# A change to a kernel

A Trainium2 kernel in raw Bass. Each change is traced through the code before it is run; then its result is given, and at the end why.

## The inputs

From the reference program:

~~~python
kernel_name = 'mk_recurrent_d4_jaxref_r8_c09f49'
~~~

The reference program's inputs, by name, type and shape:

~~~text
L0_attn_x: float32 [2, 1024, 128]
L0_attn_W_x: float32 [128, 96]
L0_attn_W_dt: float32 [64, 128]
L0_attn_b_dt: float32 [128]
L0_attn_A_log: float32 [128, 16]
L0_attn_D: float32 [128]
L0_attn_W_out: float32 [128, 128]
L0_attn_b_out: float32 [128]
L0_ffn_expert_tokens: float32 [8, 128]
L0_ffn_W1: float32 [8, 128, 512]
L0_ffn_b1: float32 [8, 512]
L0_ffn_W2: float32 [8, 512, 512]
L0_ffn_b2: float32 [8, 512]
L0_ffn_W3: float32 [8, 512, 128]
L0_ffn_b3: float32 [8, 128]
L1_attn_mask: bool [256, 256]
L1_attn_Wq: float32 [128, 128]
L1_attn_Wk: float32 [128, 128]
L1_attn_Wv: float32 [128, 128]
L1_attn_Wout: float32 [128, 128]
L1_ffn_gate_w: float32 [8, 128]
L1_ffn_w1: float32 [8, 128, 256]
L1_ffn_w2: float32 [8, 256, 128]
L1_ffn_w3: float32 [8, 128, 256]
L2_attn_Wq: float32 [128, 128]
L2_attn_bq: float32 [128]
L2_attn_Wv: float32 [128, 128]
L2_attn_bv: float32 [128]
L2_attn_anomaly_matrix: float32 [128, 128]
L2_ffn_router_w: float32 [16, 128]
L2_ffn_router_bias: float32 [16]
L2_ffn_up_proj: float32 [16, 128, 64]
L2_ffn_gate_proj: float32 [16, 128, 64]
L2_ffn_down_proj: float32 [16, 64, 128]
L2_ffn_sh_gate: float32 [128, 128]
L2_ffn_sh_up: float32 [128, 128]
L2_ffn_sh_down: float32 [128, 128]
L3_attn_time_maa_x: float32 [128]
L3_attn_time_maa_w: float32 [128]
L3_attn_time_maa_k: float32 [128]
L3_attn_time_maa_v: float32 [128]
L3_attn_time_maa_r: float32 [128]
L3_attn_time_maa_g: float32 [128]
L3_attn_time_maa_w1: float32 [128, 160]
L3_attn_time_maa_w2: float32 [5, 32, 128]
L3_attn_time_decay: float32 [128]
L3_attn_time_decay_w1: float32 [128, 64]
L3_attn_time_decay_w2: float32 [64, 128]
L3_attn_time_faaaa: float32 [2, 64]
L3_attn_Wr: float32 [128, 128]
L3_attn_Wk: float32 [128, 128]
L3_attn_Wv: float32 [128, 128]
L3_attn_Wg: float32 [128, 128]
L3_attn_Wo: float32 [128, 128]
L3_attn_ln_w: float32 [128]
L3_attn_ln_b: float32 [128]
L3_ffn_ln1_g: float32 [128]
L3_ffn_ln1_b: float32 [128]
L3_ffn_ln2_g: float32 [128]
L3_ffn_ln2_b: float32 [128]
L3_ffn_wq: float32 [128, 128]
L3_ffn_bq: float32 [128]
L3_ffn_wk: float32 [128, 128]
L3_ffn_bk: float32 [128]
L3_ffn_wv: float32 [128, 128]
L3_ffn_bv: float32 [128]
L3_ffn_wo: float32 [128, 128]
L3_ffn_bo: float32 [128]
L3_ffn_gate_w: float32 [128, 8]
L3_ffn_gate_b: float32 [8]
L3_ffn_w1: float32 [8, 128, 512]
L3_ffn_b1: float32 [8, 512]
L3_ffn_w2: float32 [8, 512, 128]
L3_ffn_b2: float32 [8, 128]
~~~

## The kernel

This version passes the check below. Parts that the changes do not touch are left out, as marked.

~~~python
# ... lines 1 to 4 stand in the diff
ALU = mybir.AluOpType
# ... lines 6 to 11 stand in the diff
BATCH, SEQ = 2, 1024
TOK = BATCH * SEQ
# ... lines 14 to 20 stand in the diff
WC = 16
NWC = TOK // WC
class Layout:
    def __init__(self, parts):
        self.at, self.width = {}, 0
        for name, p, n in parts:
            self.at[name] = (self.width, p, n)
# ... lines 28 to 41 left out
CONSTS = Layout([
    ("ident", 128, 128), ("ones", 128, 128), ("mean", 128, 128), ("head_ones", 128, 128), ("head_mean", 128, 128),
    ("iota", 128, 16), ("even", 128, 1), ("odd", 128, 1), ("eps_1e5", 128, 1), ("eps_scan", 128, 1),
    ("eps_wkv", 128, 1), ("start", 128, 16), ("zero", 128, 1),
])
class Kit:
# ... lines 48 to 57 stand in the diff
    def c(self, name):
        a, p, n = CONSTS.at[name]
        return self.consts[0:p, a:a + n]
    def bank(self, b):
        return self.psum[:, b, :]
class Stage:
    def __init__(self, kit, name):
        self.kit, self.name, self.stack, self.sems = kit, name, ExitStack(), []
# ... lines 66 to 71 left out
    def block(self):
        return self.stack.enter_context(self.kit.nc.Block())
# ... lines 74 to 81 left out
class Arrivals:
    def __init__(self, nc, ctx):
        def sems(name, n):
            return [ctx.enter_context(nc.semaphore(f"{name}{r}")) for r in range(n)]
        self.small, self.sel = sems("small_loaded", 1)[0], sems("sel_loaded", 1)[0]
        self.heads = [sems("heads1_stored", 2), sems("heads3_stored", 2)]
        self.experts = [sems("experts0_loaded", 2), sems("experts1_loaded", 1), sems("experts2_loaded", 1),
                        sems("experts3_loaded", E3_RING)]
def load_inputs(kit, arrivals, x_dram, small_dram, consts_dram, sel_dram, x, sel_slot):
    with Stage(kit, "load") as st:
        x_loaded, consts_loaded = st.sem("x_loaded"), st.sem("consts_loaded")
        block = st.block()
        @block.sync
        def _(sp):
            sp.dma_start(kit.slot(x), x_dram).then_inc(x_loaded, 16)
            sp.dma_start(kit.small[:, :], small_dram).then_inc(arrivals.small, 16)
            sp.dma_start(flat_slots(kit, sel_slot, 3)[0:96, 0:40 * P], sel_dram).then_inc(arrivals.sel, 16)
            sp.wait_ge(x_loaded, 16)
        @block.scalar
        def _(act):
            act.dma_start(kit.consts[:, :], consts_dram).then_inc(consts_loaded, 16)
            act.wait_ge(consts_loaded, 16)
def await_small(kit, arrivals):
    with Stage(kit, "small") as st:
        block = st.block()
        @block.sync
        def _(sp):
            sp.wait_ge(arrivals.small, 16)
def cast_selectors(kit, arrivals, sel_slot):
    with Stage(kit, "sel") as st:
        block = st.block()
        @block.vector
        def _(dve):
            dve.wait_ge(arrivals.sel, 16)
            nc = kit.nc
            nc.vector.tensor_copy(kit.sel[:, :, :].rearrange("p a b -> p (a b)"), flat_slots(kit, sel_slot, 3)[0:96, 0:40 * P])
def start_experts(kit, name, sources, cols, landed):
    with Stage(kit, name) as st:
        block = st.block()
        @block.sync
        def _(sp):
            for r, source in enumerate(sources):
                sp.dma_start(kit.experts[:, r * cols:(r + 1) * cols], source).then_inc(landed[r], 16)
def store_output(kit, out_dram, x, stored):
    with Stage(kit, "store") as st:
        block = st.block()
        @block.sync
        def _(sp):
            sp.dma_start(out_dram, kit.slot(x)).then_inc(stored, 16)
            sp.wait_ge(stored, 16)
def layer_norm(kit, name, src, dst, square, stat, gamma=None, beta=None):
    nc = kit.nc
    with Stage(kit, name) as st:
# ... lines 135 to 140 left out
        block = st.block()
        @block.tensor
        def _(pe):
            for c in range(NC):
                nc.tensor.matmul(kit.bank(c), kit.c("mean"), kit.chunk(src, c), start=True, stop=True).then_inc(mean_ready, 1)
            for j in range(NT):
                pe.wait_ge(squared, j // 4 + 1)
                last = nc.tensor.matmul(kit.psum[:, 4, j:j + 1], kit.slot(square)[:, j * P:(j + 1) * P],
# ... lines 149 to 152 left out
                nc.tensor.matmul(kit.bank(c), kit.c("ones"), kit.chunk(square, c), start=True, stop=True).then_inc(bcast_ready, 1)
# ... lines 154 to 174 left out
        def _(act):
            for c in range(NC):
                act.wait_ge(centered, c + 1)
                nc.scalar.activation(kit.chunk(square, c), kit.chunk(dst, c), ACT.Square).then_inc(squared, 1)
            act.wait_ge(var_ready, 1)
            nc.scalar.activation(std, kit.psum[:, 4, 0:NT], ACT.Sqrt, bias=kit.c("eps_1e5")).then_inc(std_ready, 1)
def project(kit, name, jobs, fills=()):
    nc = kit.nc
    with Stage(kit, name) as st:
        product, by_act, by_dve, filled = map(st.sem, ("product", "by_act", "by_dve", "filled"))
        block = st.block()
        steps = [(job, c) for job in jobs for c in range(NC)]
        by_dve_alone = len(jobs) == 1 and jobs[0][4] is not None
        @block.gpsimd
        def _(pool):
            for i, (memory, value) in enumerate(fills):
                if i >= 1:
                    pool.wait_ge(filled, i)
                nc.gpsimd.memset(memory, value).then_inc(filled, 1)
        @block.tensor
        def _(pe):
            for i, ((dst, w, src, bias, plus), c) in enumerate(steps):
                if i >= 8:
                    pe.wait_ge(by_act if i % 2 == 0 else by_dve, (i - 8) // 2 + 1)
                nc.tensor.matmul(kit.bank(i % 8), kit.w(w), kit.chunk(src, c), start=True, stop=True).then_inc(product, 1)
        @block.scalar
        def _(act):
            for i, ((dst, w, src, bias, plus), c) in enumerate(steps):
                if i % 2 == 0 and not by_dve_alone:
                    act.wait_ge(product, i + 1)
                    nc.scalar.activation(kit.chunk(dst, c), kit.bank(i % 8), ACT.Identity,
                                         bias=kit.w(bias) if bias else 0.0).then_inc(by_act, 1)
# ... lines 207 to 223 left out
        neg_abs, exped, logged, own, a_exp = map(st.sem, ("neg_abs", "exped", "logged", "own", "a_exp"))
        block = st.block()
        bc = kit.slot(rows)[0:32, :]
        @block.tensor
        def _(pe):
            for c in range(NC):
                nc.tensor.matmul(kit.bank(c)[0:64], kit.w("W_x")[:, 0:64], kit.chunk(xn, c), start=True, stop=True).then_inc(proj, 1)
            for c in range(NC):
                nc.tensor.matmul(kit.bank(4 + c)[0:32], kit.w("W_x")[:, 64:96], kit.chunk(xn, c), start=True, stop=True).then_inc(proj, 1)
            for c in range(NC):
                pe.wait_ge(low_ready, c + 1)
                nc.tensor.matmul(kit.bank(c), kit.w("W_dt"), kit.chunk(low, c)[0:64], start=True, stop=True).then_inc(z_ready, 1)
# ... lines 236 to 272 left out
    index_f, first, second = field(528, 8), field(656, experts), field(912, experts)
# ... lines 274 to 278 left out
    part = [padded[:, :, 32 * s:32 * s + experts] for s in range(3)]
    part_bf16 = field(1472, experts).bitcast(BF16)[:, :, 0:experts]
    rest = field(1728, experts)
# ... lines 282 to 284 left out
        logits, exp_in, exp_out, own = map(st.sem, ("logits", "exp_in", "exp_out", "own"))
        padded_ready, weights_ready, turned = map(st.sem, ("padded", "weights", "turned"))
        block = st.block()
        @block.gpsimd
        def _(pool):
            nc.gpsimd.memset(padded, 0.0).then_inc(padded_ready, 1)
# ... lines 291 to 375 left out
        block = st.block()
        @block.tensor
        def _(pe):
            for i, m in enumerate(matrices):
                if i >= 2:
                    pe.wait_ge(by_act if i % 2 == 0 else by_dve, i // 2)
                for c in range(NC):
                    last = nc.tensor.matmul(kit.bank(4 * (i % 2) + c), kit.sel[0:96, m, :], parts[:, c * CH:(c + 1) * CH],
                                            start=True, stop=True)
                last.then_inc(spread_ready, 1)
        @block.scalar
        def _(act):
            for i in range(0, len(matrices), 2):
                act.wait_ge(spread_ready, i + 1)
                nc.scalar.activation(outs[i], kit.psum[:, 0:4, :].rearrange("p a b -> p (a b)"),
                                     ACT.Copy).then_inc(by_act, 1)
        @block.vector
        def _(dve):
            for i in range(1, len(matrices), 2):
                dve.wait_ge(spread_ready, i + 1)
                nc.vector.tensor_copy(outs[i], kit.psum[:, 4:8, :].rearrange("p a b -> p (a b)")).then_inc(by_dve, 1)
def merge(kit, name, x, s, tmp, g=None):
    nc = kit.nc
    with Stage(kit, name) as st:
        gated, own = map(st.sem, ("gated", "own"))
        block = st.block()
        @block.scalar
        def _(act):
            for c in range(NC):
                nc.scalar.activation(kit.chunk(tmp, c), kit.bank(4 + c) if g is None else kit.chunk(g, c), ACT.Silu).then_inc(gated, 1)
        @block.vector
        def _(dve):
            for c in range(NC):
                dve.wait_ge(gated, c + 1)
                nc.vector.tensor_tensor(kit.chunk(tmp, c), kit.chunk(tmp, c), kit.chunk(s, c), ALU.mult).then_inc(own, 1)
                dve.wait_ge(own, c + 1)
                nc.vector.tensor_tensor(kit.chunk(x, c), kit.chunk(x, c), kit.chunk(tmp, c), ALU.add)
HID = 512
HB = HID // P
E0_COLS = HID + HB * HID + HB * P
N_EXP0 = 8
def experts_and_scan(kit, dram, landed, xn, weights, acc, h1, h2, delta, rows, stacked, rest, du, suffix, y, halves):
    nc = kit.nc
    steps = [(e, c) for e in range(N_EXP0) for c in range(NC)]
# ... lines 420 to 423 left out
    w3 = [kit.experts[:, (b + 1) * E0_COLS - HB * P:(b + 1) * E0_COLS].rearrange("p (k n) -> p k n", n=P) for b in range(2)]
# ... lines 425 to 427 left out
    decay, inv, work, scan, tmp = halves
    n_bc = 2 * NSTATE
    bc, rest = kit.slot(rows)[0:n_bc], kit.slot(rest)[0:n_bc]
# ... lines 431 to 433 left out
    with Stage(kit, "e0") as st:
        hidden, gelu_done, expert_out, taken, own = map(st.sem, ("hidden", "gelu", "expert_out", "taken", "own"))
        b_spread, c_spread, decay_ready, log_ready, inv_ready = map(st.sem, ("b", "c", "decay", "log", "inv"))
        high_ready, rest_ready, middle_ready, low_ready, du_ready, prepared = map(st.sem, ("high", "rest", "middle", "low", "du", "prepared"))
        b_used, decayed, scanned, c_used, weighted, y_ready = map(st.sem, ("b_used", "decayed", "scanned", "c_used", "weighted", "y"))
        block = st.block()
        @block.sync
        def _(sp):
            for e in range(2, N_EXP0):
                sp.wait_ge(expert_out, NC * (e - 1))
                sp.dma_start(kit.experts[:, (e % 2) * E0_COLS:(e % 2 + 1) * E0_COLS], dram[e]).then_inc(landed[e % 2], 16)
        @block.tensor
        def _(pe):
# ... lines 447 to 466 left out
            def third(i):
# ... lines 468 to 471 left out
                for k in range(HB):
                    last = nc.tensor.matmul(kit.bank(4 + i % 2), w3[e % 2][:, k, :], kit.chunk(h2[i % 2], k), start=k == 0, stop=k == HB - 1)
                last.then_inc(expert_out, 1)
            def spread_row(i, row, done):
                for c in range(2):
                    at = i % 2 * SEQ + c * CH
                    last = nc.tensor.matmul(kit.bank(6 + c), kit.sel[0:96, row, :], parts[:, at:at + CH], start=True, stop=True)
# ... lines 479 to 541 left out
        def _(dve):
            def scan_step(i):
                at = i % 2 * SEQ
# ... lines 545 to 550 left out
                nc.vector.tensor_tensor(work, work, decay, ALU.mult).then_inc(decayed, 1)
                dve.wait_ge(decayed, i + 1)
                nc.vector.tensor_tensor_scan(scan, kit.c("ones")[:, 0:1].broadcast_to([P, SEQ]), work, 0.0,
                                             ALU.mult, ALU.add).then_inc(scanned, 1)
                dve.wait_ge(scanned, i + 1)
                dve.wait_ge(c_spread, i + 1)
                nc.vector.tensor_tensor(work, scan, spread_banks, ALU.mult).then_inc(c_used, 1)
            def gate(i):
# ... lines 559 to 563 left out
                nc.vector.scalar_tensor_tensor(out, kit.bank(4 + i % 2), kit.w("e_b3")[:, e:e + 1],
                                               weights[e][:, c * CH:(c + 1) * CH], ALU.add, ALU.mult).then_inc(taken, 1)
                if e > 0:
                    dve.wait_ge(taken, i + 1)
                    nc.vector.tensor_tensor(kit.chunk(acc, c), kit.chunk(acc, c), gated, ALU.add).then_inc(own, 1)
            for b, t in enumerate(sequences):
                dve.wait_ge(high_ready, b + 1)
                nc.vector.tensor_tensor(rest[:, t], bc[:, t], parts[0:n_bc, t], ALU.subtract).then_inc(rest_ready, 1)
# ... lines 572 to 576 left out
            for b, t in enumerate(sequences):
                dve.wait_ge(middle_ready, b + 1)
                nc.vector.tensor_tensor(parts[2 * n_bc:3 * n_bc, t], rest[:, t], middle[:, t], ALU.subtract).then_inc(low_ready, 1)
            dve.wait_ge(middle_ready, 2 * BATCH)
            nc.vector.tensor_tensor(kit.slot(du), kit.slot(delta), kit.slot(xn), ALU.mult).then_inc(du_ready, 1)
            nc.vector.tensor_scalar(kit.slot(y), kit.slot(xn), kit.w("D"), None, ALU.mult).then_inc(prepared, 1)
# ... lines 583 to 590 left out
        def _(pool):
            for i in range(n_steps):
                at = i % 2 * SEQ
                pool.wait_ge(c_used, i + 1)
                pool.wait_ge(inv_ready, i + 1)
                if i == 0:
                    pool.wait_ge(prepared, 1)
                if i >= 1:
                    pool.wait_ge(y_ready, i)
# ... lines 600 to 656 stand in the diff
    n_tiles = KT * n_heads
    n_units = 2 * n_tiles
    AHEAD = 2 * KT
    LAG = 2
    STACKED_AHEAD = 4
# ... lines 662 to 682 stand in the diff
        block = st.block()
        def wide_a(n):
            return kit.psum[:, 2 * (n % 2):2 * (n % 2) + 2, :].rearrange("p a b -> p (a b)")
        def bank_b(u):
            return kit.bank(4 + u % 2)
        def weigh(pe, m):
            i, t = m // KT, m % KT
            b, h = heads[i]
            pe.wait_ge(exped, 2 * (m + 1))
            if t == 0 and i >= 2:
                pe.wait_ge(evacuated, i - 1)
            for j in range(4):
                last = nc.tensor.matmul(kit.bank(6 + i % 2)[32 * j:32 * j + 2 * DH, 0:QC], v[:, KT * b + t, h, :],
                                        probs[:, (2 * m + j // 2) % RING, j % 2 * QC:(j % 2 + 1) * QC],
                                        start=t == 0, stop=t == KT - 1)
            last.then_inc(summed, 1)
        def take(act, i):
            act.wait_ge(summed, KT * (i + 1))
            if i >= 2:
                act.wait_ge(stored[i % 2], 16 * (i // 2))
            nc.scalar.activation(evac[:, i % 2], kit.bank(6 + i % 2)[:, 0:QC], ACT.Copy).then_inc(evacuated, 1)
        @block.tensor
# ... lines 705 to 728 stand in the diff
                if m >= 0:
                    turned_scores(2 * m)
                if n < n_tiles:
                    wide_scores(n)
                if m >= 0:
                    turned_scores(2 * m + 1)
                if m >= LAG:
                    weigh(pe, m - LAG)
            for m in range(n_tiles - LAG, n_tiles):
                weigh(pe, m)
        @block.gpsimd
        def _(pool):
# ... lines 741 to 759 stand in the diff
                store(pool, i)
        @block.vector
        def _(dve):
            def turn(i):
                dve.wait_ge(max_split, i + 1)
                if i >= 2:
                    dve.wait_ge(max_placed[(i - 2) % 4], 16 * 4 * ((i - 2) // 4 + 1))
                nc.vector.transpose(turned[:, i % 2], max_parts[:, i % 2]).then_inc(max_turned, 1)
            def invert(s):
# ... lines 769 to 775 stand in the diff
                dve.wait_ge(spread_back[s], 16)
                normal = kit.slot(out)[rows, b * SEQ:(b + 1) * SEQ]
                nc.vector.tensor_tensor(normal, normal, den[rows, b * SEQ:(b + 1) * SEQ], ALU.mult)
            nc.vector.memset(squares, 0.0)
            nc.vector.memset(kit.psum[:, 6:8, :], 0.0).then_inc(zeroed, 1)
            for i in range(n_heads):
                if i >= 2:
                    dve.wait_ge(max_split, i - 1)
                for t in range(KT):
# ... lines 785 to 790 left out
                    dve.wait_ge(scores_a, KT * i + t + 1)
                    nc.vector.tensor_reduce(neg_max[:, i % 2, t:t + 1], wide_a(KT * i + t), AX.X, ALU.max, negate=True).then_inc(maxed, 1)
# ... lines 793 to 796 left out
                divide(s)
        @block.sync
        def _(sp):
            def stack(i):
# ... lines 801 to 825 stand in the diff
                sp.dma_start(den[DH * first:DH * end, b * SEQ:(b + 1) * SEQ],
                             inv_dram[HEADS * b + first:HEADS * b + end].unsqueeze(1).broadcast_to([end - first, DH, SEQ])).then_inc(spread_back[s], 16)
            for i in range(STACKED_AHEAD):
# ... lines 829 to 835 stand in the diff
                    stack(i + STACKED_AHEAD)
                if i == HEADS + 4:
                    gather(0)
                if i == HEADS + 6:
# ... lines 840 to 848 left out
        def _(act):
            for u in range(n_units):
                act.wait_ge(scores_b, u + 1)
                if u >= RING:
                    act.wait_ge(summed, (u - RING) // 2 + 1)
                nc.scalar.activation(probs[:, u % RING, :], bank_b(u), ACT.Exp, scale=scale).then_inc(exped, 1)
# ... lines 855 to 857 left out
E1_HID = 256
E1_COLS = 3 * E1_HID
def experts_swiglu(kit, name, landed, xn, weights, blocks, up, gate, down, gates, acts):
    nc = kit.nc
    steps = [(m, c) for m in range(blocks) for c in range(NC)]
    with Stage(kit, name) as st:
        product, silu_done, gated, weighted = map(st.sem, ("product", "silu", "gated", "weighted"))
        block = st.block()
# ... lines 866 to 868 left out
        def _(pe):
            pe.wait_ge(landed, 16)
            for i in range(len(steps) + 2):
                if i < len(steps):
# ... lines 873 to 876 left out
                    nc.tensor.matmul(kit.bank(2 * (i % 2) + 1), weight(up(m)), kit.chunk(xn, c), start=True,
                                     stop=True).then_inc(product, 1)
# ... lines 879 to 887 left out
        def _(act):
            for i, (m, c) in enumerate(steps):
                act.wait_ge(product, i + 1)
                if i >= 4:
                    act.wait_ge(gated, i - 2)
                nc.scalar.activation(kit.chunk(gates, i % 4), kit.bank(2 * (i % 2)), ACT.Silu).then_inc(silu_done, 1)
# ... lines 894 to 903 left out
def norm_attention(kit, name, xn, out, square, scaled, q, tq, values, probs, turned, result):
    nc = kit.nc
    norm, inv, row_scale = (kit.scratch[:, a:a + NT] for a in (0, 16, 32))
    neg_max, row_sum, inv_sum = (kit.scratch[:, a:a + NT] for a in (48, 64, 80))
    diag = kit.slot(square).rearrange("p (j q) -> p j q", q=P)
    with Stage(kit, name + "_rows") as st:
        squared, sum_ready, norm_ready, diag_ready, bcast_ready, own = map(st.sem, ("squared", "sum", "norm", "diag", "bcast", "own"))
        block = st.block()
        @block.tensor
        def _(pe):
            for j in range(NT):
                pe.wait_ge(squared, j // 4 + 1)
                last = nc.tensor.matmul(kit.psum[:, 4, j:j + 1], kit.slot(square)[:, j * P:(j + 1) * P],
# ... lines 917 to 920 left out
                nc.tensor.matmul(kit.bank(c), kit.c("ones"), kit.chunk(square, c), start=True, stop=True).then_inc(bcast_ready, 1)
        @block.scalar
        def _(act):
            for c in range(NC):
                nc.scalar.activation(kit.chunk(square, c), kit.chunk(xn, c), ACT.Square).then_inc(squared, 1)
            act.wait_ge(sum_ready, 1)
            nc.scalar.activation(norm, kit.psum[:, 4, 0:NT], ACT.Sqrt).then_inc(norm_ready, 1)
# ... lines 928 to 946 left out
    with Stage(kit, name + "_v") as st:
        v_ready = st.sem("v")
        block = st.block()
        @block.tensor
        def _(pe):
            for j in range(NT):
                nc.tensor.matmul(kit.bank(j // 4)[:, (j % 4) * P:(j % 4 + 1) * P], kit.slot(scaled)[:, j * P:(j + 1) * P],
                                 kit.w("v2"), start=True, stop=True).then_inc(v_ready, 1)
        @block.vector
        def _(dve):
            for g in range(4):
                dve.wait_ge(v_ready, 4 * g + 4)
                nc.vector.tensor_tensor(v[:, 4 * g:4 * g + 4, :], kit.bank(g).rearrange("p (j n) -> p j n", n=P),
                                        kit.w("bv2").unsqueeze(1).broadcast_to([P, 4, P]), ALU.add)
    with Stage(kit, name) as st:
        scores, maxed, bias_ready, exped, p_turned = map(st.sem, ("scores", "maxed", "bias", "exped", "p_turned"))
        pt_copied, ctx_ready, ctx_scaled, ctx_turned, copied, own = map(st.sem, ("pt", "ctx", "ctx_scaled", "ctx_turned", "copied", "own"))
        block = st.block()
# ... lines 965 to 1038 left out
        own, mix_ready, tanh_ready = map(st.sem, ("own", "mix", "tanh"))
        m_ready, m_used = st.sem("m"), st.sem("m_used")
        block = st.block()
# ... lines 1042 to 1075 left out
        def _(act):
            for n in range(2 * NC):
                m, c = (P if n < NC else 32), n % NC
                act.wait_ge(mix_ready, n + 1)
                nc.scalar.activation(kit.chunk(mix + n // NC, c)[0:m], kit.bank(c)[0:m], ACT.Tanh).then_inc(tanh_ready, 1)
    with Stage(kit, name + "_decay") as st:
        low, tanh_done, full, exp_done = map(st.sem, ("low", "tanh", "full", "exp"))
        block = st.block()
        @block.tensor
        def _(pe):
            for c in range(NC):
                nc.tensor.matmul(kit.bank(c)[0:64], kit.w("decay_w1"), kit.chunk(w, c), start=True, stop=True).then_inc(low, 1)
            for c in range(NC):
                pe.wait_ge(tanh_done, c + 1)
                nc.tensor.matmul(kit.bank(4 + c), kit.w("decay_w2"), kit.chunk(t1, c)[0:64], start=True, stop=True).then_inc(full, 1)
# ... lines 1091 to 1102 left out
def wkv(kit, name, r, kk, v_in, v, w, y, rd, t0, t1, head_decay, tail_decay, key_even, key_odd, v_tok, states):
# ... lines 1104 to 1108 left out
    PER = NWC // NC
    with Stage(kit, name + "_near") as st:
        pair, spread_ready, used, own = map(st.sem, ("pair", "spread", "used", "own"))
        added = st.sem("added")
        block = st.block()
        @block.vector
        def _(dve):
# ... lines 1116 to 1120 left out
            def produce(d):
                T = ring[d % 4]
# ... lines 1123 to 1135 left out
            for d in range(WC):
# ... lines 1137 to 1141 left out
                T = ring[d % 4]
# ... lines 1143 to 1145 left out
        def _(pool):
            for d in range(WC):
                T = ring[d % 4]
# ... lines 1149 to 1155 left out
        def _(pe):
            for d in range(WC):
                n = WC - d
                T = ring[d % 4]
# ... lines 1160 to 1172 left out
        own, turned, turned_used, v_ready, keys_ready = map(st.sem, ("own", "turned", "turned_used", "v", "keys"))
        block = st.block()
# ... lines 1175 to 1200 left out
        def _(pe):
            for j in range(NT):
                nc.tensor.matmul(kit.bank(4 + j // 4)[:, (j % 4) * P:(j % 4 + 1) * P], kit.slot(v_in)[:, j * P:(j + 1) * P],
                                 kit.w("Wv"), start=True, stop=True).then_inc(v_ready, 1)
            pe.wait_ge(keys_ready, 1)
            for j in range(NT):
                nc.tensor.transpose(kit.bank(j // 4)[:, (j % 4) * P:(j % 4 + 1) * P], kit.slot(kk)[:, j * P:(j + 1) * P],
                                    kit.c("ident")).then_inc(turned, 1)
        @block.scalar
        def _(act):
            for g in range(4):
                act.wait_ge(v_ready, 4 * g + 4)
                nc.scalar.activation(vt[:, 4 * g:4 * g + 4, :], kit.bank(4 + g).rearrange("p (j n) -> p j n", n=P), ACT.Copy)
# ... lines 1214 to 1218 left out
        block = st.block()
# ... lines 1220 to 1271 left out
def group_norm(kit, name, y, square, stat, g):
    nc = kit.nc
    with Stage(kit, name) as st:
        mean_ready, centered, squared, var_ready, std_ready, own = map(st.sem, ("mean", "centered", "squared", "var", "std", "own"))
        silu_done = st.sem("silu")
        block = st.block()
        @block.tensor
        def _(pe):
            for c in range(NC):
                nc.tensor.matmul(kit.bank(c), kit.c("head_mean"), kit.chunk(y, c), start=True, stop=True).then_inc(mean_ready, 1)
            for c in range(NC):
                pe.wait_ge(squared, c + 1)
                nc.tensor.matmul(kit.bank(4 + c), kit.c("head_mean"), kit.chunk(square, c), start=True, stop=True).then_inc(var_ready, 1)
# ... lines 1285 to 1312 left out
def experts_relu(kit, name, dram, landed, xn, weights, rows, hidden_slots):
    nc = kit.nc
    n_exp = 8
    steps = [(e, c) for e in range(n_exp) for c in range(NC)]
# ... lines 1317 to 1321 left out
    with Stage(kit, name) as st:
        hidden, relu_done, weighted, expert_done = map(st.sem, ("hidden", "relu", "weighted", "expert_done"))
        block = st.block()
        @block.sync
        def _(sp):
            for e in range(E3_RING, n_exp):
                r = e % E3_RING
                sp.wait_ge(expert_done, e - E3_RING + 1)
                sp.dma_start(kit.experts[:, r * E3_COLS:(r + 1) * E3_COLS], dram[e]).then_inc(landed[r], 16)
        @block.tensor
        def _(pe):
            for i in range(len(steps) + 1):
# ... lines 1334 to 1341 left out
                if i >= 1:
# ... lines 1343 to 1346 left out
                    for k in range(HB):
                        last = nc.tensor.matmul(kit.bank(4 + c), w2(e, k), kit.chunk(hidden_slots[(i - 1) % 2], k), start=False,
                                                stop=e == n_exp - 1 and k == HB - 1)
                    if c == NC - 1:
                        last.then_inc(expert_done, 1)
        @block.scalar
        def _(act):
            for i, (e, c) in enumerate(steps):
                for m in range(HB):
                    act.wait_ge(hidden, HB * i + m + 1)
                    nc.scalar.activation(kit.chunk(hidden_slots[i % 2], m), kit.bank(m), ACT.Relu,
                                         bias=kit.w("f_b1")[:, HB * e + m:HB * e + m + 1]).then_inc(relu_done, 1)
        @block.vector
        def _(dve):
            for i, (e, c) in enumerate(steps):
                dve.wait_ge(relu_done, HB * (i + 1))
                h = kit.slot(hidden_slots[i % 2]).rearrange("p (m t) -> p m t", t=CH)
                nc.vector.tensor_tensor(h, h, kit.chunk(weights[e], c).unsqueeze(1).broadcast_to([P, HB, CH]),
                                        ALU.mult).then_inc(weighted, 1)
def add_banks(kit, name, dst, a):
    nc = kit.nc
    with Stage(kit, name) as st:
        block = st.block()
        @block.vector
        def _(dve):
            nc.vector.tensor_tensor(kit.slot(dst), kit.slot(a), kit.psum[:, 4:8, :].rearrange("p a b -> p (a b)"), ALU.add)
X, XN, RES = 0, 1, 2
WEIGHTS = list(range(5, 13))
SEL_SLOT = 15
def layer0(kit, dram, arrivals):
    landed = arrivals.experts[0]
    start_experts(kit, "x0", [dram[0], dram[1]], E0_COLS, landed)
    layer_norm(kit, "n0", X, XN, 3, 4)
    await_small(kit, arrivals)
    weights = [kit.slot(3 + e // 2).bitcast(BF16)[:, e % 2 * TOK:(e % 2 + 1) * TOK] for e in range(N_EXP0)]
    router(kit, "r0", XN, "tokens", None, 8, "half", rows=None, stacked=8, work=9, tmp=10)
    cast_selectors(kit, arrivals, SEL_SLOT)
    spread_rows(kit, "sp0", 8, range(8), weights)
    scan_inputs(kit, XN, low=14, delta=10, suffix=11, rows=15)
    halves = flat_slots(kit, 15, 3)
    experts_and_scan(kit, dram, landed, XN, weights, acc=2, h1=[7, 8], h2=[9, 10], delta=10, rows=15, stacked=14, rest=16,
                     du=13, suffix=11, y=12, halves=[halves[:, a * SEQ:(a + 1) * SEQ] for a in range(5)])
    project(kit, "scan_out", [(3, "W_out", 12, "b_out", None)])
# ... lines 1390 to 1404 stand in the diff
    norm_attention(kit, "a2", XN, RES, 3, 4, 5, 6, 7, 8, 9, 10)
    router(kit, "r2", XN, "router", "router_bias", 16, "top", rows=None, stacked=4, work=5, tmp=6)
    spread_rows(kit, "sp2", 4, range(32, 40), [kit.slot(i) for i in WEIGHTS])
    experts_swiglu(kit, "e2", landed[0], XN, lambda m: WEIGHTS[m] if m < 8 else None, 9,
                   up=lambda m: (m if m < 8 else 25) * P, gate=lambda m: (8 + m if m < 8 else 24) * P,
                   down=lambda m: (16 + m if m < 8 else 26) * P, gates=13, acts=14)
# ... lines 1411 to 1432 stand in the diff
        block = st.block()
        @block.vector
        def _(dve):
            nc.vector.tensor_scalar(kit.slot(slot), kit.slot(slot), kit.w(bias), None, ALU.add)
def allocate(nc, ctx):
    def sb(name, shape, dt=F32):
        return ctx.enter_context(nc.sbuf_tensor(name, shape, dt))
    return Kit(nc, sb("slots", [P, SLOTS, TOK]), sb("small_sb", [P, SMALL.width]), sb("consts_sb", [P, CONSTS.width]),
               sb("experts", [P, EXPERT_COLS]), sb("sel_sb", [96, 40, P], BF16),
               ctx.enter_context(nc.psum_tensor("psum", [P, 8, CH], F32)), sb("scratch", [P, 1024]))
EXPERT_COLS = 6144
def recurrent_layers(nc, x, small, consts, sel, experts0, experts1, experts2, experts3, out):
    with ExitStack() as ctx:
# ... lines 1446 to 1455 stand in the diff
    out = np.zeros((128, a.shape[1]), a.dtype)
    out[:a.shape[0]] = a
    return out
def block_rows(a):
    s, d, n = a.shape
    out = np.zeros((s, d, s, n), a.dtype)
# ... lines 1462 to 1469 left out
def small_weights(i):
    w = {
# ... lines 1472 to 1480 left out
        "router": i["L2_ffn_router_w"].T, "router_bias": np.tile(i["L2_ffn_router_bias"], (128, 1)),
# ... lines 1482 to 1494 left out
        "gate3": i["L3_ffn_gate_w"], "gate_b3": np.tile(i["L3_ffn_gate_b"], (128, 1)),
        "f_b1": np.reshape(i["L3_ffn_b1"], (32, 128)).T, "f_b2": i["L3_ffn_b2"],
    }
    return np.concatenate([rows128(w[name]) for name in SMALL.at], 1)
def constants():
    p = np.arange(128)
    head = (p[:, None] // WKV_HEAD == p[None, :] // WKV_HEAD).astype(np.float32)
    one = np.ones((128, 128), np.float32)
    c = {
        "ident": np.eye(128), "ones": one, "mean": one / 128, "head_ones": head, "head_mean": head / WKV_HEAD,
        "iota": np.tile(np.arange(16), (128, 1)), "even": column(p // WC % 2 == 0), "odd": column(p // WC % 2 == 1),
        "eps_1e5": one[:, :1] * 1e-5, "eps_scan": one[:, :1] * 1e-12, "eps_wkv": one[:, :1] * (1e-5 * 64),
        "start": np.tile(np.arange(16) == 0, (128, 1)), "zero": one[:, :1] * 0,
    }
    return np.concatenate([c[name].astype(np.float32) for name in CONSTS.at], 1)
def selectors():
    s = np.zeros((96, 40, 128), np.float32)
    for part in range(3):
# ... lines 1513 to 1524 left out
def expert_weights2(i):
    pairs = [np.concatenate([np.concatenate([i[f"L2_ffn_{n}_proj"][2 * m], i[f"L2_ffn_{n}_proj"][2 * m + 1]], 1)
                             for m in range(8)], 1) for n in ("up", "gate")]
    down = np.concatenate([np.concatenate([i["L2_ffn_down_proj"][2 * m], i["L2_ffn_down_proj"][2 * m + 1]], 0)
# ... lines 1529 to 1548 left out
~~~

## The check

Each version is built for the chip and then run in the instruction-level simulator with its race detector on. The run must end, and the outputs must be finite and agree with the reference within bounds. A version can fail by a data race, a semaphore race, a deadlock, NaN or inf, wrong values, a read of memory that it has not written, or a refusal by the build. The simulator fills memory that was never written with NaN and refuses most reads of bytes that still belong to an earlier tile. The race detector takes semaphore waits and drains, with what follows from them, as order. Queue order serves between TensorE's matmuls and transposes, except in the row-tile case below; on another engine it does not order a compute instruction's write after an earlier compute instruction's read, whatever the distance. It also counts as data races, when nothing orders them, two engines on one PSUM bank and 32-partition quadrant, reads included; two matmuls from different row tiles of one tiling mode into one bank and quadrant; and two Pool instructions in which different Q7 cores both read or both write the same 16 partitions, the cores being counted from each operand's start partition. A wait on an engine's compute instruction covers its earlier compute instructions. Most reads of SBUF or PSUM bytes last written under another tensor's name are refused, padding included.

## Change 1, to the kernel above

~~~diff
--- before.py
+++ after.py
@@ -1,4 +1,4 @@
-from contextlib import ExitStack
+from contextlib import ExitStack, contextmanager
 import numpy as np
 import concourse.bass as bass
 from concourse import mybir
@@ -6,6 +6,7 @@
 ACT = mybir.ActivationFunctionType
 F32 = mybir.dt.float32
 BF16 = mybir.dt.bfloat16
+F32R = mybir.dt.float32r
 U32 = mybir.dt.uint32
 AX = mybir.AxisListType
 P = 128
@@ -14,7 +15,8 @@
 NT = TOK // P
 CH = 512
 NC = TOK // CH
-SLOTS = 18
+SLOTS = 12
+UPPER = 6
 NSTATE = 16
 HEADS, DH = 16, 8
 WKV_HEAD = 64
@@ -48,10 +50,22 @@
     def __init__(self, nc, slots, small, consts, experts, sel, psum, scratch):
         self.nc, self.slots, self.small, self.consts = nc, slots, small, consts
         self.experts, self.sel, self.psum, self.scratch = experts, sel, psum, scratch
+        self.upper, self.scopes = None, 0
+    def scoped(self, name, shape):
+        self.scopes += 1
+        return self.nc.sbuf_tensor(f"{name}_{self.scopes}", shape, F32)
+    @contextmanager
+    def upper_slots(self):
+        with self.scoped("upper", [P, UPPER, TOK]) as self.upper:
+            yield
+        self.upper = None
+    def run_of(self, i, n):
+        assert i + n <= SLOTS or i >= SLOTS
+        return self.slots[:, i:i + n, :] if i < SLOTS else self.upper[:, i - SLOTS:i - SLOTS + n, :]
     def slot(self, i):
-        return self.slots[:, i, :]
+        return self.run_of(i, 1)[:, 0, :]
     def chunk(self, i, c):
-        return self.slots[:, i, c * CH:(c + 1) * CH]
+        return self.slot(i)[:, c * CH:(c + 1) * CH]
     def w(self, name):
         a, p, n = SMALL.at[name]
         return self.small[0:p, a:a + n]
@@ -600,57 +614,61 @@
                 nc.gpsimd.tensor_tensor(tmp, work, inv, ALU.mult).then_inc(weighted, 1)
                 pool.wait_ge(weighted, i + 1)
                 nc.gpsimd.tensor_tensor(kit.slot(y)[:, at:at + SEQ], kit.slot(y)[:, at:at + SEQ], tmp, ALU.add).then_inc(y_ready, 1)
-PARTS = 3
-BLOCK_ROWS = DH * PARTS
-PAIR_ROWS = 96
-FULL_ROWS = PAIR_ROWS + 3
-BF16_ONES = float(np.array([0x3F803F80], np.uint32).view(np.float32)[0])
+PARTS = 2
+ROWS = DH * PARTS * PARTS
+FULL_ROWS = ROWS + PARTS
+HALF = 64
 STACKS = 12
 SQ = 32
 KT = SEQ // P
 def flat_slots(kit, i, n):
-    return kit.slots[:, i:i + n, :].rearrange("p a b -> p (a b)")
-def attention(kit, name, heads_stored, xn, weights, out, q_stack, k_stack, sums, values, work):
+    return kit.run_of(i, n).rearrange("p a b -> p (a b)")
+def attention(kit, name, heads_stored, xn, weights, out, sums, low_q, values, work):
+    with kit.scoped("q_stack", [P, STACKS // 2, SEQ]) as qs, kit.scoped("k_stack", [P, STACKS // 2, SEQ]) as ks:
+        attend(kit, name, heads_stored, xn, weights, out, qs, ks, sums, low_q, values, work)
+def attend(kit, name, heads_stored, xn, weights, out, qs, ks, sums, low_q, values, work):
     nc = kit.nc
     wq, wk, wv, bq, bk = weights
-    q, k = work, work + 1
-    qs_f32, ks_f32 = flat_slots(kit, q_stack, 3), flat_slots(kit, k_stack, 3)
-    qs, ks = (f32.bitcast(BF16).rearrange("p (r t) -> p r t", r=STACKS) for f32 in (qs_f32, ks_f32))
     v = flat_slots(kit, values, 2).rearrange("p (j h n) -> p j h n", h=HEADS, n=2 * DH)
-    project(kit, name + "_qk", [(q, wq, xn, bq, None), (k, wk, xn, bk, None)],
-            fills=[(v, 1.0), (ks_f32[64:FULL_ROWS], BF16_ONES)])
-    split = kit.experts[:, :].bitcast(BF16).rearrange("p (w s t) -> p w s t", w=2, s=3)
+    k_parts = kit.experts[:, 0:2 * TOK].rearrange("p (s t) -> p s t", s=PARTS)
+    q_parts = kit.experts[:, 2 * TOK:3 * TOK], kit.slot(low_q)
     with Stage(kit, name + "_prep") as st:
-        tile_ready, v_ready = map(st.sem, ("tile", "v"))
-        high, mid, rest = map(st.sem, ("high", "mid", "rest"))
-        block = st.block()
-        @block.tensor
-        def _(pe):
+        product, tile_ready, v_ready, filled = map(st.sem, ("product", "tile", "v", "filled"))
+        high, low = map(st.sem, ("high", "low"))
+        block = st.block()
+        jobs = [(wq, bq, q_parts[0], q_parts[1]), (wk, bk, k_parts[:, 0], k_parts[:, 1])]
+        steps = [(job, c, slice(c * CH, (c + 1) * CH)) for job in jobs for c in range(NC)]
+        @block.tensor
+        def _(pe):
+            for i, ((w, bias, to_high, to_low), c, at) in enumerate(steps):
+                nc.tensor.matmul(kit.bank(i), kit.w(w), kit.chunk(xn, c), start=True, stop=True).then_inc(product, 1)
             for j in range(NT):
+                if j % 4 == 0:
+                    pe.wait_ge(low, j // 4 + 1)
                 nc.tensor.matmul(kit.bank(j // 4)[:, (j % 4) * P:(j % 4 + 1) * P], kit.slot(xn)[:, j * P:(j + 1) * P],
                                  kit.w(wv), start=True, stop=True).then_inc(tile_ready, 1)
         @block.scalar
         def _(act):
-            for w, src in enumerate((q, k)):
-                nc.scalar.activation(split[:, w, 0], kit.slot(src), ACT.Copy).then_inc(high, 1)
-            for w, src in enumerate((q, k)):
-                act.wait_ge(rest, w + 1)
-                nc.scalar.activation(split[:, w, 1], kit.slot(src), ACT.Copy).then_inc(mid, 1)
+            for i, ((w, bias, to_high, to_low), c, at) in enumerate(steps):
+                act.wait_ge(product, i + 1)
+                nc.scalar.activation(to_high[:, at].bitcast(F32R), kit.bank(i), ACT.Identity,
+                                     bias=kit.w(bias) if bias else 0.0).then_inc(high, 1)
+            act.wait_ge(filled, 1)
             for g in range(4):
                 act.wait_ge(tile_ready, 4 * g + 4)
                 nc.scalar.activation(v[:, 4 * g:4 * g + 4, :, 0:DH], kit.bank(g).rearrange("p (j h n) -> p j h n", j=4, n=DH),
                                      ACT.Copy).then_inc(v_ready, 1)
         @block.vector
         def _(dve):
-            for w, src in enumerate((q, k)):
-                dve.wait_ge(high, w + 1)
-                nc.vector.tensor_tensor(kit.slot(src), kit.slot(src), split[:, w, 0], ALU.subtract).then_inc(rest, 1)
-            for w, src in enumerate((q, k)):
-                dve.wait_ge(mid, w + 1)
-                nc.vector.tensor_tensor(split[:, w, 2], kit.slot(src), split[:, w, 1], ALU.subtract)
+            for i, ((w, bias, to_high, to_low), c, at) in enumerate(steps):
+                dve.wait_ge(high, i + 1)
+                nc.vector.scalar_tensor_tensor(to_low[:, at].bitcast(F32R), kit.bank(i), kit.w(bias) if bias else 0.0, to_high[:, at],
+                                               ALU.add, ALU.subtract).then_inc(low, 1)
         @block.gpsimd
         def _(pool):
-            nc.gpsimd.memset(qs_f32[64:PAIR_ROWS], 0.0)
+            nc.gpsimd.memset(v, 1.0).then_inc(filled, 1)
+    def stack_of(i):
+        return HALF * (i // 2 % 2), (i // 4 * 2 + i % 2) % (STACKS // 2)
     scale = 1.0 / float(np.sqrt(np.float32(DH)))
     heads = [(b, h) for b in range(BATCH) for h in range(HEADS)]
     n_heads = len(heads)
@@ -662,21 +680,20 @@
     RING = 16
     QC = SEQ // 4
     probs = flat_slots(kit, work, 4).rearrange("p (r t) -> p r t", t=CH)
-    evac = kit.slot(sums)[:, 0:2 * QC].rearrange("p (r t) -> p r t", t=QC)
-    packed = kit.slot(sums)[:, SEQ:SEQ + 3 * P].rearrange("p (s n) -> p s n", n=P)
-    den = kit.slot(sums + 1)
+    evac = kit.scratch[:, 256:256 + 2 * QC].rearrange("p (r t) -> p r t", t=QC)
+    packed = kit.scratch[:, 256 + 2 * QC:256 + 2 * QC + P]
+    den = kit.slot(sums)
     heads_dram = nc.dram_tensor(name + "_heads", (n_heads, SQ, SEQ), F32, kind="Internal").ap()
     inv_dram = nc.dram_tensor(name + "_inv", (n_heads, SEQ), F32, kind="Internal").ap()
     shares = [(0, 0, HEADS), (1, 0, 12), (1, 12, HEADS)]
     neg_max = kit.scratch[:, 32:32 + 2 * KT].rearrange("p (r n) -> p r n", n=KT)
-    max_rest = kit.scratch[:, 64:64 + 2 * KT].rearrange("p (r n) -> p r n", n=KT)
-    squares = kit.scratch[:, 128:256].bitcast(BF16).rearrange("p (w r n) -> p w r n", w=2, n=2 * SQ)
-    max_parts, turned = squares[:, 0, :, 0:SQ], squares[:, 1, :, 0:SQ]
+    squares = kit.scratch[:, 128:256].rearrange("p (w r n) -> p w r n", w=2, n=SQ)
+    max_parts, turned = squares[:, 0], squares[:, 1]
     with Stage(kit, name) as st:
         stacked = [st.sem(f"stacked{r}") for r in range(STACKS)]
         scores_a, maxed, max_split, max_turned = map(st.sem, ("scores_a", "maxed", "max_split", "max_turned"))
         max_placed = [st.sem(f"placed{j}") for j in range(4)]
-        scores_b, exped, summed, evacuated, own = map(st.sem, ("scores_b", "exped", "summed", "evacuated", "own"))
+        scores_b, exped, summed, evacuated, own, ones_ready = map(st.sem, ("scores_b", "exped", "summed", "evacuated", "own", "ones"))
         stored, zeroed = heads_stored, st.sem("zeroed")
         inverted = st.sem("inverted")
         gathered, inv_stored, spread_back = ([st.sem(f"{what}{s}") for s in range(3)] for what in ("gathered", "inv_stored", "spread_back"))
@@ -705,24 +722,28 @@
         def _(pe):
             def wide_scores(n):
                 i, t = n // KT, n % KT
-                r = i % STACKS
+                base, r = stack_of(i)
+                rows = slice(base, base + ROWS)
                 if t == 0:
-                    pe.wait_ge(stacked[r], 16 * 2 * PARTS * (i // STACKS + 1))
+                    pe.wait_ge(stacked[i % STACKS], 16 * 2 * PARTS * (i // STACKS + 1))
                 if n >= 2:
                     pe.wait_ge(maxed, n - 1)
                 for c in range(2):
-                    last = nc.tensor.matmul(kit.bank(2 * (n % 2) + c), qs[0:PAIR_ROWS, r, t * P:(t + 1) * P],
-                                            ks[0:PAIR_ROWS, r, c * CH:(c + 1) * CH], start=True, stop=True)
+                    last = nc.tensor.matmul(kit.bank(2 * (n % 2) + c), qs[rows, r, t * P:(t + 1) * P].bitcast(F32R),
+                                            ks[rows, r, c * CH:(c + 1) * CH].bitcast(F32R), start=True, stop=True)
                 last.then_inc(scores_a, 1)
             def turned_scores(u):
                 i, t, c = u // 2 // KT, u // 2 % KT, u % 2
-                r = i % STACKS
+                base, r = stack_of(i)
+                rows = slice(base, base + FULL_ROWS)
+                if u == 0:
+                    pe.wait_ge(ones_ready, 2)
                 if u % (2 * KT) == 0:
                     pe.wait_ge(max_placed[i % 4], 16 * 4 * (i // 4 + 1))
                 if u >= 2:
                     pe.wait_ge(exped, u - 1)
-                nc.tensor.matmul(bank_b(u), ks[0:FULL_ROWS, r, t * P:(t + 1) * P],
-                                 qs[0:FULL_ROWS, r, c * CH:(c + 1) * CH], start=True, stop=True).then_inc(scores_b, 1)
+                nc.tensor.matmul(bank_b(u), ks[rows, r, t * P:(t + 1) * P].bitcast(F32R),
+                                 qs[rows, r, c * CH:(c + 1) * CH].bitcast(F32R), start=True, stop=True).then_inc(scores_b, 1)
             pe.wait_ge(zeroed, 1)
             for n in range(n_tiles + AHEAD):
                 m = n - AHEAD
@@ -741,19 +762,18 @@
             def store(pool, i):
                 pool.wait_ge(evacuated, i + 1)
                 nc.gpsimd.dma_start(heads_dram[i].rearrange("r (j n) -> j r n", j=4), evac[:, i % 2]).then_inc(stored[i % 2], 16)
+            for n, base in enumerate((0, HALF)):
+                nc.gpsimd.memset(ks[base + ROWS:base + FULL_ROWS], 1.0).then_inc(ones_ready, 1)
+                pool.wait_ge(ones_ready, n + 1)
             for i in range(n_heads):
                 r = i % 2
                 part = [max_parts[:, r, KT * j:KT * j + KT] for j in range(PARTS)]
                 pool.wait_ge(maxed, KT * (i + 1))
                 if i >= 2:
                     pool.wait_ge(max_turned, i - 1)
-                nc.gpsimd.tensor_copy(part[0], neg_max[:, r]).then_inc(own, 1)
-                pool.wait_ge(own, 3 * i + 1)
-                nc.gpsimd.tensor_tensor(max_rest[:, r], neg_max[:, r], part[0], ALU.subtract).then_inc(own, 1)
-                pool.wait_ge(own, 3 * i + 2)
-                nc.gpsimd.tensor_copy(part[1], max_rest[:, r]).then_inc(own, 1)
-                pool.wait_ge(own, 3 * i + 3)
-                nc.gpsimd.tensor_tensor(part[2], max_rest[:, r], part[1], ALU.subtract).then_inc(max_split, 1)
+                nc.gpsimd.tensor_copy(part[0].bitcast(F32R), neg_max[:, r]).then_inc(own, 1)
+                pool.wait_ge(own, i + 1)
+                nc.gpsimd.tensor_tensor(part[1].bitcast(F32R), neg_max[:, r], part[0], ALU.subtract).then_inc(max_split, 1)
                 if i >= 3:
                     store(pool, i - 3)
             for i in range(n_heads - 3, n_heads):
@@ -769,7 +789,7 @@
                 b, first, end = shares[s]
                 rows = slice(KT * first, KT * end)
                 dve.wait_ge(gathered[s], 16 * 2)
-                nc.vector.reciprocal(packed[rows, s], packed[rows, s]).then_inc(inverted, 1)
+                nc.vector.reciprocal(packed[rows], packed[rows]).then_inc(inverted, 1)
             def divide(s):
                 b, first, end = shares[s]
                 rows = slice(DH * first, DH * end)
@@ -801,25 +821,25 @@
                 b, h = heads[i]
                 if i >= STACKS:
                     sp.wait_ge(scores_b, 2 * KT * (i - STACKS + 1))
+                base, r = stack_of(i)
                 for j in range(PARTS):
-                    rows = slice(BLOCK_ROWS * j, BLOCK_ROWS * (j + 1))
-                    part = split[DH * h:DH * h + DH, 0, j:j + 1, b * SEQ:(b + 1) * SEQ].broadcast_to([DH, PARTS, SEQ])
-                    sp.dma_start(qs[rows, i % STACKS, :], part).then_inc(stacked[i % STACKS], 16)
-                    sp.dma_start(ks[rows, i % STACKS, :],
-                                 split[DH * h:DH * h + DH, 1, :, b * SEQ:(b + 1) * SEQ]).then_inc(stacked[i % STACKS], 16)
+                    rows = slice(base + PARTS * DH * j, base + PARTS * DH * (j + 1))
+                    part = q_parts[j][DH * h:DH * h + DH, b * SEQ:(b + 1) * SEQ].unsqueeze(1).broadcast_to([DH, PARTS, SEQ])
+                    sp.dma_start(qs[rows, r, :], part).then_inc(stacked[i % STACKS], 16)
+                    sp.dma_start(ks[rows, r, :], k_parts[DH * h:DH * h + DH, :, b * SEQ:(b + 1) * SEQ]).then_inc(stacked[i % STACKS], 16)
             def gather(s):
                 b, first, end = shares[s]
                 last = HEADS * b + end - 1
                 for r in range(2):
                     sp.wait_ge(stored[r], 16 * ((last - r) // 2 + 1))
                 taken = heads_dram[HEADS * b + first:HEADS * b + end]
-                sp.dma_start(packed[KT * first:KT * end, s],
+                sp.dma_start(packed[KT * first:KT * end],
                              taken[:, DH, :]).then_inc(gathered[s], 16)
                 sp.dma_start(kit.slot(out)[DH * first:DH * end, b * SEQ:(b + 1) * SEQ], taken[:, 0:DH, :]).then_inc(gathered[s], 16)
             def keep_inverse(s):
                 b, first, end = shares[s]
                 sp.wait_ge(inverted, s + 1)
-                sp.dma_start(inv_dram[HEADS * b + first:HEADS * b + end], packed[KT * first:KT * end, s]).then_inc(inv_stored[s], 16)
+                sp.dma_start(inv_dram[HEADS * b + first:HEADS * b + end], packed[KT * first:KT * end]).then_inc(inv_stored[s], 16)
             def spread_inverse(s):
                 b, first, end = shares[s]
                 sp.wait_ge(inv_stored[s], 16)
@@ -829,7 +849,8 @@
                 stack(i)
             for i in range(n_heads):
                 sp.wait_ge(max_turned, i + 1)
-                rows = qs[PAIR_ROWS:FULL_ROWS, i % STACKS, :].rearrange("p (n b t) -> p n b t", n=KT, t=SQ)
+                base, r = stack_of(i)
+                rows = qs[base + ROWS:base + FULL_ROWS, r, :].rearrange("p (n b t) -> p n b t", n=KT, t=SQ)
                 for b in range(P // SQ):
                     sp.dma_start(rows[:, :, b, :], turned[SQ * b:SQ * b + PARTS * KT, i % 2]).then_inc(max_placed[i % 4], 16)
                 if i + STACKED_AHEAD < n_heads:
@@ -1390,15 +1411,16 @@
     merge(kit, "m0", X, 3, 4, g=2)
 def layer1(kit, dram, landed, heads_stored):
     layer_norm(kit, "n1", X, XN, 3, 4)
-    attention(kit, "a1", heads_stored, XN, ("q1", "k1", "v1", None, None), RES, q_stack=3, k_stack=6, sums=9, values=11, work=13)
+    attention(kit, "a1", heads_stored, XN, ("q1", "k1", "v1", None, None), RES, sums=9, low_q=10, values=3, work=5)
     start_experts(kit, "x1", [dram], 8 * E1_COLS, landed)
     project(kit, "o1", [(3, "o1", RES, None, XN)])
     router(kit, "r1", XN, "gate1", None, 8, "scores", rows=None, stacked=4, work=5, tmp=6)
-    spread_rows(kit, "sp1", 4, range(8), [kit.slot(i) for i in WEIGHTS])
-    experts_swiglu(kit, "e1", landed[0], XN, lambda m: WEIGHTS[m // 2], 16,
-                   up=lambda m: m // 2 * E1_COLS + E1_HID + m % 2 * P, gate=lambda m: m // 2 * E1_COLS + m % 2 * P,
-                   down=lambda m: m // 2 * E1_COLS + 2 * E1_HID + m % 2 * P, gates=13, acts=14)
-    merge(kit, "m1", X, 3, 13)
+    with kit.upper_slots():
+        spread_rows(kit, "sp1", 4, range(8), [kit.slot(i) for i in WEIGHTS])
+        experts_swiglu(kit, "e1", landed[0], XN, lambda m: WEIGHTS[m // 2], 16,
+                       up=lambda m: m // 2 * E1_COLS + E1_HID + m % 2 * P, gate=lambda m: m // 2 * E1_COLS + m % 2 * P,
+                       down=lambda m: m // 2 * E1_COLS + 2 * E1_HID + m % 2 * P, gates=13, acts=14)
+        merge(kit, "m1", X, 3, 13)
 def layer2(kit, dram, landed):
     start_experts(kit, "x2", [dram], 27 * P, landed)
     layer_norm(kit, "n2", X, XN, 3, 4)
@@ -1411,22 +1433,24 @@
     merge(kit, "m2", X, RES, 13)
 def layer3(kit, dram, landed, heads_stored):
     layer_norm(kit, "n3", X, XN, 3, 4)
-    wkv_inputs(kit, "w3", XN, xx=2, r=3, kk=4, v_in=5, g=6, w=7, v=8, mix=9, t0=14, t1=15)
-    wkv(kit, "w3", r=3, kk=4, v_in=5, v=8, w=7, y=9, rd=2, t0=10, t1=11, head_decay=12, tail_decay=13, key_even=14,
-        key_odd=15, v_tok=16, states=10)
-    group_norm(kit, "gn", 9, 3, 4, 6)
-    project(kit, "o3", [(RES, "Wo", 9, None, None)])
+    with kit.upper_slots():
+        wkv_inputs(kit, "w3", XN, xx=2, r=3, kk=4, v_in=5, g=6, w=7, v=8, mix=9, t0=14, t1=15)
+        wkv(kit, "w3", r=3, kk=4, v_in=5, v=8, w=7, y=9, rd=2, t0=12, t1=13, head_decay=14, tail_decay=15, key_even=10,
+            key_odd=11, v_tok=16, states=12)
+        group_norm(kit, "gn", 9, 3, 4, 6)
+        project(kit, "o3", [(RES, "Wo", 9, None, None)])
     layer_norm(kit, "f1", XN, 3, 4, 5, "ln1_g", "ln1_b")
-    attention(kit, "a3", heads_stored, 3, ("q3", "k3", "v3", "bq3", "bk3"), 3, q_stack=4, k_stack=7, sums=10, values=12, work=14)
+    attention(kit, "a3", heads_stored, 3, ("q3", "k3", "v3", "bq3", "bk3"), 3, sums=10, low_q=11, values=4, work=6)
     start_experts(kit, "x3", [dram[e] for e in range(E3_RING)], E3_COLS, landed)
     add_bias(kit, "bv", 3, "bv3")
     project(kit, "fo", [(5, "o3", 3, "bo3", XN)])
     layer_norm(kit, "f2", 5, 3, 6, 7, "ln2_g", "ln2_b")
     router(kit, "r3", 3, "gate3", "gate_b3", 8, "first", rows=6, stacked=7, work=8, tmp=9)
-    spread_rows(kit, "sp3", 7, range(8), [kit.slot(i) for i in range(8, 16)])
-    experts_relu(kit, "e3", dram, landed, 3, list(range(8, 16)), 6, [16, 17])
-    add_banks(kit, "fg", 4, 5)
-    merge(kit, "m3", X, RES, 6, g=4)
+    with kit.upper_slots():
+        spread_rows(kit, "sp3", 7, range(8), [kit.slot(i) for i in range(8, 16)])
+        experts_relu(kit, "e3", dram, landed, 3, list(range(8, 16)), 6, [16, 17])
+        add_banks(kit, "fg", 4, 5)
+        merge(kit, "m3", X, RES, 6, g=4)
 def add_bias(kit, name, slot, bias):
     nc = kit.nc
     with Stage(kit, name) as st:
@@ -1446,10 +1470,12 @@
         kit = allocate(nc, ctx)
         stored = ctx.enter_context(nc.semaphore("stored"))
         arrivals = Arrivals(nc, ctx)
-        load_inputs(kit, arrivals, x, small, consts, sel, X, SEL_SLOT)
-        layer0(kit, experts0, arrivals)
+        with kit.upper_slots():
+            load_inputs(kit, arrivals, x, small, consts, sel, X, SEL_SLOT)
+            layer0(kit, experts0, arrivals)
         layer1(kit, experts1, arrivals.experts[1], arrivals.heads[0])
-        layer2(kit, experts2, arrivals.experts[2])
+        with kit.upper_slots():
+            layer2(kit, experts2, arrivals.experts[2])
         layer3(kit, experts3, arrivals.experts[3], arrivals.heads[1])
         store_output(kit, out, X, stored)
 def rows128(a, p=128):
~~~

### Trace

1. The diff, in order:
 - F32R and `contextmanager` are imported. `SLOTS` goes from 18 to 12, with `UPPER = 6`.
 - `Kit` gets `scoped`, `upper_slots` and `run_of`. `slot`, `chunk` and `flat_slots` go through `run_of`.
 - Constants: `PARTS` 3→2, `ROWS` 32, `FULL_ROWS` 34, `HALF` 64.
 - `attention` opens scoped `qs`/`ks` [128,6,1024]. The `_qk` projection moves into `_prep`, on banks 0–7, with semaphores `product`, `high`, `low`, `filled`.
 - `evac`, `packed` and `squares` are in scratch; `packed` loses its share index; `ones_ready` is new.
 - The score matmuls read F32R rows at base 0 or 64. The Pool split of the maximum has two parts.
 - `stack`, `gather`, `keep_inverse` and max placement are re-indexed.
 - The layers get new slot numbers and `upper_slots` scopes.

2. Space. Old slots: 18·8192 = 147456 bytes. New: 12·8192 = 98304, plus either upper 6·8192 = 49152, or `qs` and `ks`, 2·6·1024·4 = 49152. Never both: layer1 opens upper after `attention` returns, and layer3 closes it before `f1`. The peak is the old total.

3. Does an index reach upper while it is None, or cross slot 12? In layer1 `attention` uses 1, 2, 3–4, 5–8, 9, 10. In layer3 it uses 3, 4–5, 6–9, 10, 11. Slot 12 of `WEIGHTS`, gates 13 and acts 14 are inside the `with`. `flat_slots(kit, 15, 3)` maps to upper 3..5. `experts_relu` slots 16 and 17 are inside. The wkv renaming is a permutation: 10,11→12,13; 12,13→14,15; 14,15→10,11. Its bodies are mostly left out, so whether each upper byte is written before its read there cannot be traced.

4. Prep, banks. Steps i=0..7 write bank i once. ACT waits `product` i+1 and writes high; DVE waits `high` i+1, reads bank i and the high part, and increments `low`. So ACT and DVE do not meet on a bank. The V matmuls re-enter bank j//4: j=0 waits `low` 1, j=4 waits 2, j=12 waits 4. Bank 3 was last read by DVE step 3, whose increment is `low` 4. Closed, since that DVE step itself followed ACT's read.

5. Prep, operands. `scalar_tensor_tensor` has one PSUM tensor and one SBUF tensor, which VectorE allows. It yields (bank+bias)−high. `memset(v, 1.0)` increments `filled`, and ACT waits 1 before writing `v[..., 0:DH]`. `k_parts` covers experts columns 0–4095 and q high 4096–6143, exactly 6144. Both low parts are written before the stage ends.

6. Stack placement. `stack_of`: i=0→(0,0), 1→(0,1), 2→(64,0), 3→(64,1), 4→(0,2), 11→(64,5), 12→(0,0), 31→(64,3). Twelve distinct places, then a repeat at distance 12, which `STACKS` also counts. `stack(12)` waits `scores_b` 2·8·1 = 16, the last turned matmul of head 0. The wide matmuls of head 0 precede that on PE. Four DMAs of 16 give 64, equal to `16 * 2 * PARTS`; head 12 waits 128. The increments for head 12 start only after PE passed the first wait.

7. Do the rows pair correctly? q block j holds part j of each feature twice, at row 2d+s; k holds parts s=0,1 at the same row 2d+s. Blocks j=0,1 give all four products. With 16 rows each, base+0..31 are filled before a read of `rows`.

8. Rows 32–33 and 96–97: who writes them? `ks` there by the Pool memsets over all six r, starts 32 and 96. PE waits `ones_ready` 2 at u=0. `qs` there by four DMAs from `turned[32b:32b+16]`: 16 partitions are 2 parts × 8 tiles, matching the `[2, 8, 32]` destination. PE waits `max_placed` 64·(i//4+1). For head 12 these writes come after `stack(12)` passed its `scores_b` wait on SP. No unwritten row is read.

9. Could the offset memsets collide with Pool work counted from partition 0? The memset at 32 counts core 0 for partitions 32–33; `tensor_copy` from 0 counts core 2 there. `pool.wait_ge(ones_ready, n + 1)` follows each memset, so both are complete first. The GPSIMD reference in the Trainium skill says Pool order alone does not order cores; these waits do.

10. Row tiles. Wide matmuls of heads 1 and 2 come from rows 0 and 64 and share banks 0–3. Tile n=16 uses banks 0,1 after `maxed` 15, which covers tile 14, the bank's previous user. Turned u=32 (head 2, bank 4) waits `exped` 31, so u=30 was read. Two different row tiles are therefore never open on one bank. K=34 at 64 ends at row 97, within the lower 64-row tile.

11. Maximum split. `own` is i+1, one increment per head, and gates the subtraction. `max_split` covers the earlier read of `neg_max`; DVE waits i−1 before overwriting. `squares` is 2·2·32 = 128 fp32, columns 128–255. The DVE memset precedes `maxed`, on which Pool waits. Columns 16–31 stay zero, so transpose reads written data.

12. Scratch: `neg_max` 32–47, `squares` 128–255, `evac` 256–767, `packed` 768–895. All are disjoint and below 1024. `evac` keeps its `evacuated`/`stored` pair.

13. Shared `packed`: share 0 uses rows 0–127, share 1 0–95, share 2 96–127. A race would need `gather(1)` before the DMA of `keep_inverse(0)` has read. `spread_inverse(0)` waits `inv_stored[0]` 16, which closes it if issued earlier on SP. `gather(0)` is at i=20 and `gather(1)` needs head 27's store; the deciding lines 840–848 are left out. Shares 1 and 2 touch disjoint rows whatever their order.

14. Is F32R legal and accurate? Engine-made parts are written through F32R views, so each is rounded and the residue kept; DMA and the fp32 transpose move bits, and 1.0 is exact. The Trainium skill does not say whether the build demands that every producer, such as the memset and the DMAs, be typed F32R. Nothing printed refuses it.

15. Forecast: no fault follows from the printed lines. The riskiest new access is the `turned_scores` read of rows `base+32..33`, closed by `pe.wait_ge(ones_ready, 2)` and the `max_placed` wait. Left over are the build's view of F32R producers, the unseen order around `packed`, and first writes in upper slots during wkv. A pass is expected.

Verdict before the run: it passes the check (chance of passing: 75 in 100).

### Result

The version passed the check. It also gave the right result on a Trainium2 chip.

## Why change 1 passed

A near version failed with a data race:

~~~text
RaceCondition: Serialization hazard (Pool instruction with Q7 core 0 writing SBUF partitions 32-47 then Pool instruction with Q7 core 2 writing SBUF partitions 32-47): the earlier instruction is Pool instruction #72 and engine Pool is only synchronized with Pool instructions through #71 when the current instruction issues; two Q7 cores both reading, or both writing, the same 16 SBUF partitions at the same time can corrupt data and hang the Pool engine (seen on trn2 hardware). Make the Pool engine wait for the earlier instruction's completion before it issues the current one.
Earlier instruction:
[cut]
~~~

From that version to this one:

~~~diff
--- before.py
+++ after.py
@@ -763,6 +763,7 @@
                 pool.wait_ge(evacuated, i + 1)
                 nc.gpsimd.dma_start(heads_dram[i].rearrange("r (j n) -> j r n", j=4), evac[:, i % 2]).then_inc(stored[i % 2], 16)
-            for base in (0, HALF):
+            for n, base in enumerate((0, HALF)):
                 nc.gpsimd.memset(ks[base + ROWS:base + FULL_ROWS], 1.0).then_inc(ones_ready, 1)
+                pool.wait_ge(ones_ready, n + 1)
             for i in range(n_heads):
                 r = i % 2
~~~

The easiest place to break is the Pool queue at the start of the attention stage. `nc.gpsimd.memset(ks[base + ROWS:base + FULL_ROWS], 1.0)` starts at partition 32, then at 96. Cores are counted from the operand's start, so core 0 writes partitions 32-33, then 96-97. The next Pool compute, `nc.gpsimd.tensor_copy(part[0].bitcast(F32R), neg_max[:, r])`, starts at 0, so cores 2 and 6 write there. The addresses differ, but the rule goes by partitions. Its wait on `maxed` orders nothing here, because `wide_scores` never waits for `ones_ready`.

`pool.wait_ge(ones_ready, n + 1)` after each memset closes both cases. The near version differs only in lacking that wait and its counter. Its message names core 0, then core 2, writing partitions 32-47, with Pool synchronized only through #71 and the earlier instruction being #72. That fits the memset at 32 and likely the `tensor_copy`; the printed text cuts off the instructions. The deciding rule comes from the message and the check's text. The GPSIMD reference in the Trainium skill adds that Pool order is no barrier between Q7 cores.

Elsewhere, stack reuse holds by `sp.wait_ge(scores_b, 2 * KT * (i - STACKS + 1))`, and the rows of ones by `pe.wait_ge(ones_ready, 2)`.

The trace in hindsight. Step 9 decided it. It found core 0 against core 2 on partitions 32-33 and closed the pair with the added wait, which is exactly what the near version's failure shows. The counts hold when redone: `stack(12)` waits for 16, four stacking DMAs give 64, and the peak of these buffers stays 147456 bytes.

Step 3 on wkv and step 13 on the reuse of `packed` rested partly on left-out lines. Step 14 rested on a guess about how the build treats F32R producers. The pass settles, for this kernel, that the build accepts them, and that no race or unwritten read was reported in those places. The chip run gave the right result. Step 15 named the read of the ones rows as riskiest, while the near version failed in step 9's place.

To carry over. When a change adds a Pool instruction whose operand starts at a partition other than its Pool neighbours' start, count the Q7 cores from each start and look for a Pool wait on the first one's completion, even where the addresses are disjoint.
